# A change to a kernel

A Trainium2 kernel in raw Bass. Each change is traced through the code before it is run; then its result is given, and at the end why.

## The inputs

The reference program's inputs, by name, type and shape:

~~~text
L0_attn_a_x: float32 [2, 1024, 512]
L0_attn_a_w_qkv: float32 [1536, 512]
L0_attn_a_w_out: float32 [512, 512]
L0_attn_b_in_proj_w: float32 [2320, 512]
L0_attn_b_conv_w: float32 [1280, 1, 4]
L0_attn_b_conv_b: float32 [1280]
L0_attn_b_A_log: float32 [16]
L0_attn_b_D: float32 [16]
L0_attn_b_dt_bias: float32 [16]
L0_attn_b_norm_w: float32 [1024]
L0_attn_b_out_proj_w: float32 [512, 1024]
L0_ffn_gate_w: float32 [8, 512]
L0_ffn_w1: float32 [8, 704, 512]
L0_ffn_w2: float32 [8, 512, 352]
~~~

## The kernel

This version passes the check below. Parts that the changes do not touch are left out, as marked.

~~~python
from contextlib import ExitStack, contextmanager
import concourse.bass as bass
from concourse import mybir
F32 = mybir.dt.float32
BF16 = mybir.dt.bfloat16
F32R = mybir.dt.float32r
I32 = mybir.dt.int32
U32 = mybir.dt.uint32
ALU = mybir.AluOpType
ACT = mybir.ActivationFunctionType
AX = mybir.AxisListType
P = 128
BATCH, SEQ, D = 2, 1024, 512
ROWS = BATCH * SEQ
# ... lines 15 to 17 left out
KD = D // P
EPS = 1e-5
NEG = -1e30
HEADS, HD = 16, 32
HG = P // HD
WIN = P
EXPERTS, TOPK, INTER = 8, 2, 352
KI = -(-INTER // P)
LAST_I = INTER - (KI - 1) * P
SLOTS = -(-(TOPK * ROWS + EXPERTS * (P - 1)) // (2 * P)) * 2
SPARE = P
W1E = KD * 2 * INTER
W2E = KI * D
INNER, STATE, MHEADS, MHD, TAPS = 1024, 128, 16, 64, 4
BLK = 64
# ... lines 33 to 35 left out
WIN_COLS = 2 * INNER + 2 * STATE + MHEADS
class Chain:
    def __init__(self, eng, sem, turn=0, per_turn=0):
        self.eng, self.sem, self.turn, self.per_turn, self.n = eng, sem, turn, per_turn, 0
# ... lines 40 to 48 left out
def cut(arena, at, *shape):
    n = 1
    for s in shape:
        n *= s
    v = arena[:, at:at + n]
    if len(shape) == 2:
        v = v.rearrange("p (a b) -> p a b", b=shape[1])
    if len(shape) == 3:
        v = v.rearrange("p (a b c) -> p a b c", b=shape[1], c=shape[2])
    return v, at + n
def spread(ap, axis, n):
    v = ap.unsqueeze(axis)
    shape = list(v.shape)
    shape[axis] = n
    return v.broadcast_to(shape)
@contextmanager
def stage_semaphores(nc, tag):
    taken = []
    def sem(name):
        taken.append(nc.alloc_semaphore(name=f"{tag}_{name}"))
        return taken[-1]
# ... lines 70 to 72 left out
class Core:
    def __init__(self, nc, ctx):
        self.nc, self.ctx = nc, ctx
        self.bank = [ctx.enter_context(nc.psum_tensor(f"bank{i}", [P, 512], F32)) for i in range(8)]
        def sb(name, shape, dt=F32):
            return ctx.enter_context(nc.sbuf_tensor(name, shape, dt))
        self.pool_dma = {tag: [ctx.enter_context(nc.semaphore(f"{tag}_{name}"))
                               for name in ("gathered0", "gathered1", "added")] for tag in ("moe_a", "moe_b")}
# ... lines 81 to 83 left out
        self.zero = sb("zero", [P, 8])
# ... lines 85 to 92 left out
        self.before = sb("before", [P, P], BF16)
# ... lines 94 to 99 left out
        self.gate = sb("gate", [P, KD, EXPERTS])
        self.logits = sb("logits", [P, TILES, EXPERTS])
        self.keep = sb("keep", [P, TURNS_PER_BATCH])
        left = (nc.sbuf_bytes_remaining - 64) // 4 // 8 * 8
        self.arena_offset = -(-nc.sbuf_base // 32) * 32
        self.arena = sb("arena", [P, left])
        self.left = left
        self.w1_at, self.w2_at = 0, EXPERTS * W1E
# ... lines 108 to 114 stand in the diff
        self.w1 = self.arena[:, 0:EXPERTS * W1E]
        self.w2 = self.arena[:, self.w2_at:self.work_at]
class Scoring:
    def __init__(self, core, sem, xn_rows, rows_at, at):
        self.core, self.nc = core, core.nc
        self.xn_out = xn_rows[0:ROWS].rearrange("(t p) d -> t p d", p=P)
        self.xn, rows_at = cut(core.arena, rows_at, D)
        self.xnT, _ = cut(core.arena, rows_at, KD, P)
        self.st, at = cut(core.arena, at, 6)
        self.mv, at = cut(core.arena, at, 2)
        self.var_eps, at = cut(core.arena, at, 1)
        self.rstd, at = cut(core.arena, at, 1)
        self.end = at
# ... lines 128 to 139 left out
    def normalise(self, dve, n, x):
# ... lines 141 to 143 left out
        self.nc.vector.tensor_scalar(self.xn, x, self.mv[:, 0:1], self.rstd, ALU.subtract, ALU.mult)\
            .then_inc(self.xn_ready, 1)
    def store(self, sp, n):
        sp.wait_ge(self.xn_ready, n + 1)
        where = slice(n, n + 1) if isinstance(n, int) else bass.ds(n, 1)
        sp.dma_start(self.xn_out[where].rearrange("a p d -> p a d"), self.xn.unsqueeze(1)).then_inc(self.stored, 16)
    def turn(self, pe, n, bank):
        pe.wait_ge(self.xn_ready, n + 1)
        for k in range(KD):
            last = self.nc.tensor.transpose(bank[:, k * P:k * P + P], self.xn[:, k * P:k * P + P], self.core.ident[:])
        last.then_inc(self.turned, 1)
    def turned_out(self, act, n, bank):
        act.wait_ge(self.turned, n + 1)
        after(act, self.made, n)
        self.nc.scalar.activation(self.xnT, bank[:].rearrange("p (a b) -> p a b", b=P), ACT.Copy)\
            .then_inc(self.xnT_ready, 1)
    def product(self, pe, n, bank):
        pe.wait_ge(self.xnT_ready, n + 1)
        for k in range(KD):
            last = self.nc.tensor.matmul(bank[:, 0:EXPERTS], self.xnT[:, k], self.core.gate[:, k],
                                         start=(k == 0), stop=(k == KD - 1))
        last.then_inc(self.made, 1)
    def logits_out(self, dve, n, bank):
        dve.wait_ge(self.made, n + 1)
        self.nc.vector.nop(nofuse=True)
        where = slice(n, n + 1) if isinstance(n, int) else bass.ds(n, 1)
        self.nc.vector.tensor_copy(self.core.logits[:, where].rearrange("p t e -> p (t e)"), bank[:, 0:EXPERTS])\
            .then_inc(self.ready, 1)
def rounded(core, name, at, *shape):
    n = 1
    for s in shape:
        n *= s
    v = core.nc.alloc_sbuf_tensor_at(name, [P, n], F32R, offset=core.arena_offset + 4 * at).ap()
    return cut(v, 0, *shape)[0]
PASSES = ((0, 0), (1, 0), (0, 1))
def make_constants(core, spare_rows, w_qkv):
    nc = core.nc
    with stage_semaphores(nc, "const") as sem, ExitStack() as ctx:
# ... lines 182 to 185 left out
        def _(dve):
            for ap, value in ((core.zero, 0.0), (core.ident, 0.0), (core.identb, 0.0), (core.ones, 1.0),
# ... lines 188 to 192 left out
        def _(pool):
# ... lines 194 to 200 left out
            for b in range(2):
                rows = slice(b * BLK, (b + 1) * BLK)
                m = core.ssd_mask[rows]
                g(nc.gpsimd.affine_select(out=m, in_=m, compare_op=ALU.is_ge, fill=NEG, base=0,
                                          pattern=[[0, MHEADS // 2], [1, BLK]], channel_multiplier=-1))
                g(nc.gpsimd.affine_select(out=core.upto[rows], in_=core.ones[rows, 0:BLK], compare_op=ALU.is_ge,
# ... lines 207 to 230 left out
        def _(sp):
            sp.wait_ge(base_made, 1)
            for rows in spare_rows:
                sp.dma_start(rows, zero_rows).then_inc(zeroed, 16)
            sp.wait_ge(zeroed, 16 * len(spare_rows))
        @block.scalar
        def _(act):
            act.dma_start(core.wqkv, w_qkv).then_inc(core.w_qkv_in, 16)
def attention(core, x_in, x_out, xn_rows, w_out, gate, w1_dram, w2_dram, w2_tail):
    nc, bank = core.nc, core.bank
    arena, at = core.arena, core.att_work_at
    wqkv, wo = core.wqkv, core.wo
# ... lines 243 to 253 stand in the diff
    oT, at = cut(arena, at, KD, P)
    wv_high = rounded(core, "wv_high", at, KD, D)
    wv_parts = (wv_high, rounded(core, "wv_rest", core.att_at, KD, 3 * D)[:, :, 2 * D:3 * D])
    wo_parts = (rounded(core, "wo_high", at + KD * D, KD, D), rounded(core, "wo_rest", core.att_at + 3 * KD * D, KD, D))
    at += 2 * KD * D
# ... lines 259 to 261 left out
    xres, at = cut(arena, at, 2, D)
    st, at = cut(arena, at, 6)
    mv, at = cut(arena, at, 2)
    var_eps, at = cut(arena, at, 1)
    rstd, at = cut(arena, at, 1)
    nmax, at = cut(arena, at, HEADS)
    psum_p, at = cut(arena, at, HEADS)
    rinv, at = cut(arena, at, HEADS)
    scored_at = at
    score_banks = ((bank[2], bank[3]), (bank[4], bank[5]))
    with stage_semaphores(nc, "att") as sem, ExitStack() as ctx:
        x_loaded = [sem("x_loaded0"), sem("x_loaded1")]
        again_loaded = [sem("again_loaded0"), sem("again_loaded1")]
        experts_in, gate_in, w_out_in = sem("experts_in"), sem("gate_in"), sem("w_out_in")
        chains = [sem("chain_first"), sem("chain_loop"), sem("chain_last")]
        cleared = sem("cleared")
# ... lines 278 to 283 stand in the diff
        oT_ready = sem("oT_ready")
        sums_read, weights_ready = sem("sums_read"), sem("weights_ready")
        wv_split, wo_split = sem("wv_split"), sem("wo_split")
        x_split, o_split = sem("x_split"), sem("o_split")
        out_made, added, stored = sem("out_made"), sem("added"), sem("stored")
        scored = Scoring(core, sem, xn_rows, scored_at, scored_at + 2 * D)
        assert scored.end <= core.left, scored.end - core.left
        block = ctx.enter_context(nc.Block())
        @block.sync
        def _(sp):
            for par in range(2):
                sp.dma_start(x[:, par], x_in[par]).then_inc(x_loaded[par], 16)
            for par in range(2):
# ... lines 297 to 303 stand in the diff
                sp.wait_ge(added, t + 1)
                sp.dma_start(x_out[one(t)].rearrange("a p d -> p a d"), xo.unsqueeze(1)).then_inc(stored, 16)
            def load(t, par):
                sp.wait_ge(xn_ready, t - 1)
                sp.dma_start(x[:, par:par + 1], x_in[one(t)].rearrange("a p d -> p a d")).then_inc(x_loaded[par], 16)
# ... lines 309 to 320 left out
            for t in range(TILES - 4, TILES):
                store(t, t % 2)
                if t < TILES - 2:
                    load_again(t + 2, t % 2)
# ... lines 325 to 337 stand in the diff
            def split(whole, parts, done, count):
                nc.gpsimd.tensor_copy(parts[0], whole).then_inc(done, 1)
                pool.wait_ge(done, count + 1)
                nc.gpsimd.tensor_tensor(parts[1], whole, parts[0], ALU.subtract).then_inc(done, 1)
# ... lines 342 to 370 left out
        def _(dve):
# ... lines 372 to 379 left out
            def normalise(n, par):
                dve.wait_ge(rstd_ready, n + 1)
                after(dve, x_turned, n)
                nc.vector.tensor_scalar(xn, x[:, par], mv[:, 0:1], rstd, ALU.subtract, ALU.mult).then_inc(xn_ready, 1)
# ... lines 384 to 390 stand in the diff
                    after(dve, probs_ready, 4 * t)
                for pair in range(2):
                    last = nc.vector.tensor_reduce(
                        nmax[:, HG * g + 2 * pair:HG * g + 2 * pair + 2],
# ... lines 395 to 403 left out
            def weights_out(t, g):
                heads = slice(HG * g, HG * g + HG)
# ... lines 406 to 408 left out
                nc.vector.tensor_tensor(probs[:, g % 2], probs[:, g % 2], spread(rinv[:, heads], 2, 2 * P), ALU.mult)\
# ... lines 410 to 415 left out
            def step(link, t, par, turn, first=False, front=True, load=True):
# ... lines 417 to 421 left out
                    add_input(t - 1, 1 - par, turn if par else turn - 1)
                if not first:
                    dve.wait_ge(added, t)
                    scored.statistics(dve, link, xo)
# ... lines 426 to 431 stand in the diff
                    statistics(link, t + 2, par, turn + 1)
                if front:
                    keys_out(t + 1, 1 - par)
                if not first:
# ... lines 436 to 438 left out
                if front:
                    row_max(t + 1, 0)
                probs_out(t, 3)
                if front:
# ... lines 443 to 456 stand in the diff
            row_max(0, 1)
            step(link, 0, 0, 0, first=True)
            link = Chain(dve, chains[1], 0, 4)
            step(link, 1, 1, 0)
# ... lines 461 to 470 left out
            step(link, TILES - 1, 1, TURNS - 1, front=False, load=False)
# ... lines 472 to 477 left out
        def _(act):
            def by_chunk(v):
                return v.rearrange("p (a b) -> p a b", b=P)
            def rows_out(n):
                act.wait_ge(x_turned, n + 1)
                after(act, k_made, n)
                after(act, x_split, 2 * n)
                nc.scalar.activation(xnT, by_chunk(bank[0][:]), ACT.Copy).then_inc(xnT_ready, 1)
            def queries_out(n, par):
                act.wait_ge(q_made, n + 1)
# ... lines 488 to 496 stand in the diff
                nc.scalar.activation(v[:, par], bank[0][:], ACT.Copy).then_inc(v_ready, 1)
            def exponentials(t, g):
                act.wait_ge(max_ready, 4 * t + g + 1)
                after(act, sums_read, 4 * (t - 1) + g + 1)
                after(act, probs_turned, 8 * t + 2 * (g - 1))
                for r in range(HG):
                    h = HG * g + r
# ... lines 504 to 507 left out
            def o_out(t):
# ... lines 509 to 512 left out
                nc.scalar.activation(oT, by_chunk(bank[7][:]), ACT.Copy).then_inc(oT_ready, 1)
            def step(t, par, first=False, front=True):
# ... lines 515 to 519 left out
                if front:
                    rows_out(t + 1)
                exponentials(t, 2)
                if front:
                    queries_out(t + 1, 1 - par)
# ... lines 525 to 534 stand in the diff
            with act.Fori(1, TURNS - 1) as i:
                for par in range(2):
                    step(2 * i + par, par)
            step(TILES - 2, 0)
            step(TILES - 1, 1, front=False)
# ... lines 540 to 542 left out
        def _(pe):
            def turn_rows(n):
                pe.wait_ge(xn_ready, n + 1)
                after(pe, v_ready, n)
                for k in range(KD):
                    last = nc.tensor.transpose(bank[0][:, k * P:k * P + P], xn[:, k * P:k * P + P], core.ident[:])
                last.then_inc(x_turned, 1)
            def channels(n, first, free, done):
                pe.wait_ge(free, n + 1)
                for c in range(KD):
                    for k in range(KD):
                        last = nc.tensor.matmul(bank[0][:, c * P:c * P + P],
                                                wqkv[:, k, first + c * P:first + c * P + P], xnT[:, k],
                                                start=(k == 0), stop=(k == KD - 1))
# ... lines 557 to 559 left out
            def keys(n):
                channels(n, D, q_ready, k_made)
            def new_values(n):
                pe.wait_ge(k_ready, n + 1)
                pe.wait_ge(x_split, 2 * n + 2)
                for a, b in PASSES:
                    for k in range(KD):
                        last = nc.tensor.matmul(bank[0][:], x_parts[a][:, k], wv_parts[b][:, k],
                                                start=((a, b, k) == (0, 0, 0)), stop=((a, b) == PASSES[-1] and k == KD - 1))
                last.then_inc(v_made, 1)
            def scores(t, par, turn, g):
                if g == 0:
                    pe.wait_ge(q_ready, t + 1)
                    pe.wait_ge(k_ready, t + 1)
                after(pe, probs_ready, 4 * t + g - 1)
                for r in range(HG):
                    out = score_banks[g % 2][r // 2][:, (r % 2) * 2 * P:(r % 2 + 1) * 2 * P]
                    if par == 0:
                        which = 1 - (TURNS_PER_BATCH - turn % TURNS_PER_BATCH) // TURNS_PER_BATCH
                        mask = core.att_mask[:, bass.ds(which, 1)].rearrange("p a j -> p (a j)")
# ... lines 580 to 587 stand in the diff
                for half, b in ((0, 6), (1, 1)):
                    if g == 1 and half == 1:
                        after(pe, added, t)
                    if g == 2:
# ... lines 592 to 597 left out
            def values(t, g):
# ... lines 599 to 602 left out
                for s in range(2):
                    for r in range(HG):
                        h = HG * g + r
                        last = nc.tensor.matmul(bank[7][HD * r:HD * r + HD, g * P:g * P + P],
                                                v[:, s, h * HD:h * HD + HD], probsT[:, r // 2, 2 * (r % 2) + s],
                                                start=(s == 0), stop=(s == 1))
                last.then_inc(pv_made, 1)
            def output(t):
                pe.wait_ge(o_split, 2 * t + 2)
                for a, b in PASSES:
                    for k in range(KD):
                        last = nc.tensor.matmul(bank[1][:], o_parts[a][:, k], wo_parts[b][:, k],
                                                start=((a, b, k) == (0, 0, 0)), stop=((a, b) == PASSES[-1] and k == KD - 1))
                last.then_inc(out_made, 1)
            def step(t, par, turn, first=False, front=True):
                turn_probs(t, 0)
                scores(t, par, turn, 2)
                if front:
# ... lines 621 to 624 left out
                if front:
# ... lines 626 to 631 left out
                if front:
# ... lines 633 to 637 left out
                if front:
# ... lines 639 to 641 left out
                if front:
                    scores(t + 1, 1 - par, turn_next, 1)
                values(t, 3)
                if front:
# ... lines 646 to 662 left out
            step(TILES - 1, 1, TURNS - 1, front=False)
# ... lines 664 to 667 left out
def load_w1(core, eng, w1_dram, w1_of, done):
    for e in w1_of:
        eng.dma_start(core.w1[:, e * W1E:(e + 1) * W1E], w1_dram[:, e]).then_inc(done, 16)
def load_w2(core, eng, w2_dram, w2_tail, done):
    w2 = core.w2.rearrange("p (e k d) -> p e k d", e=EXPERTS, k=KI)
    eng.dma_start(w2[:, :, 0:KI - 1], w2_dram).then_inc(done, 16)
    eng.dma_start(w2[0:LAST_I, :, KI - 1], w2_tail).then_inc(done, 16)
def experts(core, tag, x_rows, xn_rows, w1_dram, w2_dram, w2_tail, w1_of, in_w):
    arena, at = core.arena, core.work_at
    index, at = cut(arena, at, SLOTS)
    weight, at = cut(arena, at, SLOTS)
    owner, at = cut(arena, at, SLOTS)
    index, owner = index.bitcast(U32), owner.bitcast(I32)
    with stage_semaphores(core.nc, tag) as sem:
        weights_in = sem("weights_in")
        sort_rows(core, sem, index, weight, owner, at, w1_dram, w2_dram, w2_tail, w1_of, weights_in)
        run_slots(core, tag, sem, x_rows, xn_rows, index, weight, owner, weights_in, 16 * (len(w1_of) + 2), in_w, at)
def sort_rows(core, sem, index, weight, owner, at, w1_dram, w2_dram, w2_tail, w1_of, weights_in):
    nc, bank, arena = core.nc, core.bank, core.arena
    E, T, K = EXPERTS, TILES, TOPK
    logits = core.logits
    best, at = cut(arena, at, T, 8)
    which, at = cut(arena, at, T, 8)
    which_f, at = cut(arena, at, T, K)
    chosen, at = cut(arena, at, K, T * E)
    both, at = cut(arena, at, (T + 1) * E)
    both = both.bitcast(BF16)[:, 0:(T + 1) * E].rearrange("p (t e) -> p t e", e=E)
    gap, at = cut(arena, at, T)
    gap_exp, at = cut(arena, at, T)
    den, at = cut(arena, at, T)
    w, at = cut(arena, at, K, T)
    need, at = cut(arena, at, E)
    need_i, at = cut(arena, at, E)
    slots_i, at = cut(arena, at, E)
    slots, at = cut(arena, at, E)
    end, at = cut(arena, at, E)
    start, at = cut(arena, at, E)
    place, at = cut(arena, at, T * E)
    picked, at = cut(arena, at, K, T * E)
    entry, at = cut(arena, at, K * T)
    entry_i, at = cut(arena, at, K * T)
    slot_i, at = cut(arena, at, K * T)
    spot_i, at = cut(arena, at, K * T)
    slot, at = cut(arena, at, K * T)
    spot, at = cut(arena, at, K * T)
    at_spot, at = cut(arena, at, K * T, P)
    by_slot, at = cut(arena, at, 3, K * T, SLOTS)
    empty, at = cut(arena, at, SLOTS)
    index_f, at = cut(arena, at, SLOTS)
    past, at = cut(arena, at, SLOTS, E)
    owner_f, at = cut(arena, at, SLOTS)
# ... lines 719 to 722 left out
    with nc.Block() as block:
        @block.sync
        def _(sp):
            load_w1(core, sp, w1_dram, w1_of, weights_in)
            load_w2(core, sp, w2_dram, w2_tail, weights_in)
        @block.vector
        def _(dve):
# ... lines 730 to 736 left out
            nc.vector.tensor_tensor(gap, best[:, :, 1], best[:, :, 0], ALU.subtract).then_inc(gap_ready, 1)
            link(nc.vector.tensor_copy(which_f, which.bitcast(U32)[:, :, 0:K]))
            for k in range(K):
                last = nc.vector.tensor_tensor(chosen[:, k].rearrange("p (t e) -> p t e", e=E),
                                               spread(core.count[:, 0:E], 1, T), spread(which_f[:, :, k], 2, E),
# ... lines 742 to 749 left out
            link(nc.vector.tensor_tensor(w[:, 1], gap_exp, w[:, 0], ALU.mult))
            dve.wait_ge(ranks_made, 1)
            link(nc.vector.tensor_scalar(need, bank[0][:, T * E:(T + 1) * E], float(P - 1), None, ALU.add))
# ... lines 753 to 755 left out
            link(nc.vector.tensor_tensor_scan(end, slots, core.zero[:, 0:E], 0.0, ALU.add, ALU.add))
            link(nc.vector.tensor_tensor(start, end, slots, ALU.subtract))
            link(nc.vector.tensor_scalar(start, start, float(P), None, ALU.mult))
            link(nc.vector.tensor_tensor(place.rearrange("p (t e) -> p t e", e=E),
                                         bank[0][:, 0:T * E].rearrange("p (t e) -> p t e", e=E),
                                         spread(start, 1, T), ALU.add))
            link(nc.vector.tensor_tensor(picked, chosen, spread(place, 1, K), ALU.mult))
# ... lines 763 to 768 left out
            for k in range(K):
                part = slice(k * T, (k + 1) * T)
                link(nc.vector.tensor_tensor(at_spot[:, part], spread(core.count[:], 1, T),
                                             spread(spot[:, part], 2, P), ALU.is_equal))
                link(nc.vector.tensor_tensor(by_slot[:, 2, part], spread(core.count[:, 0:SLOTS], 1, T),
                                             spread(slot[:, part], 2, SLOTS), ALU.is_equal))
                nc.vector.tensor_tensor(by_slot[:, 0, part], by_slot[:, 2, part], spread(core.rowid[:], 2, SLOTS),
                                        ALU.mult)
                nc.vector.tensor_tensor(by_slot[:, 1, part], by_slot[:, 2, part], spread(w[:, k], 2, SLOTS),
                                        ALU.mult).then_inc(tables_ready, 1)
            link(nc.vector.tensor_tensor(past, spread(core.count[:, 0:SLOTS], 2, E), spread(end, 1, SLOTS), ALU.is_ge))
            link(nc.vector.tensor_reduce(owner_f, past, AX.X, ALU.add))
            link(nc.vector.tensor_scalar(owner_f, owner_f, float(E - 1), None, ALU.min))
            link(nc.vector.tensor_copy(owner, owner_f))
            dve.wait_ge(lists_made, 1)
            link(nc.vector.tensor_scalar(empty, bank[1][:, 2 * SLOTS:3 * SLOTS], -1.0, 1.0, ALU.mult, ALU.add))
            link(nc.vector.scalar_tensor_tensor(out=index_f, in0=empty, scalar=core.spareid[:], in1=bank[1][:, 0:SLOTS],
                                                op0=ALU.mult, op1=ALU.add))
# ... lines 787 to 789 left out
        def _(act):
# ... lines 791 to 793 left out
        def _(pe):
# ... lines 795 to 797 left out
            for t in range(T):
                last = nc.tensor.matmul(bank[0][:, (t + 1) * E:(T + 1) * E].rearrange("p (t e) -> p t e", e=E),
                                        core.onesb[:], spread(both[:, t], 1, T - t), start=False, stop=(t == T - 1))
# ... lines 801 to 807 left out
def run_slots(core, tag, sem, x_rows, xn_rows, index, weight, owner, weights_in, weights_count, in_w, at):
    nc, bank, arena = core.nc, core.bank, core.arena
    rows, at = cut(arena, at, 2, D)
    rowsT, at = cut(arena, at, 2, KD * P)
    silu, at = cut(arena, at, 2, INTER)
    actT, at = cut(arena, at, 2, KI, P)
    y, at = cut(arena, at, 2, D)
    from_rows, at = cut(arena, at, 2)
    to_rows, at = cut(arena, at, 2)
    from_rows, to_rows = from_rows.bitcast(U32), to_rows.bitcast(U32)
    assert at <= core.w_in_at
    w1 = core.w1.rearrange("p (e n) -> p e n", e=EXPERTS)
    w2 = core.w2.rearrange("p (e n) -> p e n", e=EXPERTS)
# ... lines 821 to 827 left out
    with nc.Block() as block:
        @block.sync
        def _(sp):
            if in_w is not None:
                sp.wait_ge(rows_turned, 2)
                sp.dma_start(core.arena[:, core.w_in_at:core.left], in_w.rearrange("p k n -> p (k n)"))\
# ... lines 834 to 836 left out
        def _(pool):
            def gather(s, par):
# ... lines 839 to 843 left out
                nc.gpsimd.indirect_dma_start(
                    out=rows[:, par], out_offset=None, in_=xn_rows,
# ... lines 846 to 869 left out
        def _(act):
            def turned(s, par):
                act.wait_ge(rows_turned, s + 1)
                after(act, up_made, s - 1)
                nc.scalar.activation(rowsT[:, par], bank[0][:], ACT.Copy).then_inc(rowsT_ready, 1)
# ... lines 875 to 878 left out
            def result(s, par):
                act.wait_ge(y_made, s + 1)
                after(act, added, 16 * (s - 1))
                nc.scalar.activation(y[:, par], bank[6 + par][:], ACT.Copy).then_inc(y_ready, 1)
# ... lines 883 to 898 left out
        def _(dve):
            def product(s, par):
# ... lines 901 to 903 left out
                nc.vector.scalar_tensor_tensor(out=silu[:, par], in0=silu[:, par], scalar=weight[:, bass.ds(s, 1)],
                                               in1=bank[2 + 2 * par][:, 0:INTER], op0=ALU.mult, op1=ALU.mult)\
# ... lines 906 to 925 left out
        def _(pe):
            def turn(s, par, turn):
                pe.wait_ge(gathered[par], 16 * turn + 16)
                after(pe, rowsT_ready, s)
                for k in range(KD):
                    last = nc.tensor.transpose(bank[0][:, k * P:k * P + P], rows[:, par, k * P:k * P + P],
                                               core.ident[:])
                last.then_inc(rows_turned, 1)
            def up(s, par, part, e):
# ... lines 935 to 937 left out
                for k in range(KD):
                    at = (2 * k + part) * INTER
                    last = nc.tensor.matmul(bank[1 + 2 * par + part][:, 0:INTER], rowsT[:, par, k * P:k * P + P],
                                            w1[:, bass.ds(e, 1), at:at + INTER].rearrange("p a n -> p (a n)"),
                                            start=(k == 0), stop=(k == KD - 1))
# ... lines 943 to 951 left out
            def expert_of(s):
                return pe.value_load(owner[0:1, bass.ds(s, 1)], min_val=0, max_val=EXPERTS - 1)
# ... lines 954 to 987 left out
def mamba(core, x_in, x_out, xn_rows, out_w, conv_w, conv_b, a_log, d_skip, dt_bias, norm_w):
    nc, bank, arena = core.nc, core.bank, core.arena
    H = MHEADS
    halo = TAPS - 1
    at = core.mamba_at
    w_in, _ = cut(arena, core.w_in_at, KD, WIN_COLS)
    w_out, at = cut(arena, at, KY, D)
    taps, at = cut(arena, at, CB, TAPS)
    tap_bias, at = cut(arena, at, CB)
    norm, at = cut(arena, at, KY)
    a_row, at = cut(arena, at, H)
    d_row, at = cut(arena, at, H)
    dtb_row, at = cut(arena, at, H)
    x, at = cut(arena, at, 2, D)
    xres, at = cut(arena, at, 2, D)
    xn, at = cut(arena, at, D)
    xnT, at = cut(arena, at, KD, P)
    cin = []
    for par in range(2):
        c, at = cut(arena, at, CB, halo + P)
        cin.append(c)
    conv, at = cut(arena, at, CB, P)
    xc, at = cut(arena, at, 2, CB, P)
    zs, at = cut(arena, at, 2, INNER)
    decays, at = cut(arena, at, 2, H // 2, BLK)
    mixed, at = cut(arena, at, H, P)
    steps = core.halves
    xs_at = at
    xs, at = cut(arena, at, INNER)
    xskip, at = cut(arena, at, INNER)
    xdt, at = cut(arena, at, INNER)
    xlast, at = cut(arena, at, INNER)
    state, at = cut(arena, at, INNER)
    ysum, at = cut(arena, at, INNER)
    y, at = cut(arena, at, INNER)
    state_mid = y
    yT, at = cut(arena, at, KY, P)
    xo, at = cut(arena, at, D)
    b_rows, at = cut(arena, at, 2, STATE)
    st, at = cut(arena, at, 6)
    mv, at = cut(arena, at, 2)
    var_eps, at = cut(arena, at, 1)
    rstd, at = cut(arena, at, 1)
    u, at = cut(arena, at, H)
    mag, at = cut(arena, at, H)
    e_mag, at = cut(arena, at, H)
    ratio, at = cut(arena, at, H)
    ratio2, at = cut(arena, at, H)
    series, at = cut(arena, at, H)
    dt, at = cut(arena, at, 2, H)
    da, at = cut(arena, at, 2, H)
    da_parts, at = cut(arena, at, 2, H)
    sums, at = cut(arena, at, 4 * H)
    ncs, at = cut(arena, at, H)
    gap, at = cut(arena, at, H)
    to_end, at = cut(arena, at, H)
    exps, at = cut(arena, at, 3 * H)
    carried, at = cut(arena, at, H)
    squares, at = cut(arena, at, 1)
    mean_eps, at = cut(arena, at, 1)
    rinv, at = cut(arena, at, 1)
# ... lines 1049 to 1055 left out
    with stage_semaphores(nc, "mam") as sem, ExitStack() as ctx:
# ... lines 1057 to 1060 left out
        cleared, a_exp, a_ready = sem("cleared"), sem("a_exp"), sem("a_ready")
# ... lines 1062 to 1077 left out
        scored = Scoring(core, sem, xn_rows, xs_at, scored_at)
# ... lines 1079 to 1082 left out
        def by_chunk(v):
            return v.rearrange("p (a b) -> p a b", b=P)
        @block.sync
        def _(sp):
# ... lines 1087 to 1123 left out
        def _(pool):
            for zeros in (b_rows, mixed):
                nc.gpsimd.memset(zeros, 0.0).then_inc(cleared, 1)
# ... lines 1127 to 1162 left out
            pool.wait_ge(cleared, 5)
# ... lines 1164 to 1177 left out
        def _(dve):
            def layer_norm(link, n, par, turn):
# ... lines 1180 to 1186 left out
                nc.vector.tensor_scalar(xn, x[:, par], mv[:, 0:1], rstd, ALU.subtract, ALU.mult).then_inc(xn_ready, 1)
            def time_steps(link, n, par):
# ... lines 1189 to 1201 left out
                link(nc.vector.scalar_tensor_tensor(out=series, in0=series, scalar=1.0, in1=ratio,
                                                    op0=ALU.add, op1=ALU.mult))
                link(nc.vector.tensor_scalar(u, u, 0.0, None, ALU.max))
                link(nc.vector.scalar_tensor_tensor(out=dt[:, par], in0=series, scalar=2.0, in1=u,
                                                    op0=ALU.mult, op1=ALU.add))
                nc.vector.tensor_tensor(da[:, par], dt[:, par], a_row, ALU.mult).then_inc(da_ready, 1)
# ... lines 1208 to 1211 left out
                nc.vector.tensor_tensor(da_parts[:, 1], da[:, par], da_parts[:, 0], ALU.subtract)\
                    .then_inc(parts_ready, 1)
            def halo_in(link, n, par, keep):
                after(dve, cin_ready, 3 * n)
                link(nc.vector.tensor_scalar(cin[par][:, :, 0:halo], cin[1 - par][:, :, P:P + halo], keep, None,
                                             ALU.mult))
            def convolve(link, n, par, part):
                dve.wait_ge(cin_ready, 3 * n + part + 1)
                dve.wait_ge(tap_ready, 3 * n + part + 1)
                for k in range(halo):
                    for c in range(parts[part].start, parts[part].stop):
                        last = nc.vector.scalar_tensor_tensor(out=conv[:, c], in0=cin[par][:, c, k:k + P],
                                                              scalar=taps[:, c, k:k + 1], in1=conv[:, c],
                                                              op0=ALU.mult, op1=ALU.add)
# ... lines 1226 to 1230 left out
            def turned_out(t):
                dve.wait_ge(y_turned, t + 1)
                after(dve, out_made, t)
                for half in range(2):
                    part = slice(4 * half, 4 * half + 4)
                    last = nc.vector.tensor_tensor(yT[:, part], by_chunk(bank[5 + half][:]),
                                                   spread(norm[:, part], 2, P), ALU.mult)
                last.then_inc(yT_ready, 1)
                dve.wait_ge(squares_ready, t + 1)
                nc.vector.tensor_scalar(mean_eps, squares, 1.0 / INNER, EPS, ALU.mult, ALU.add).then_inc(mean_ready, 1)
            def put_out(t, par, turn):
# ... lines 1242 to 1245 left out
                nc.vector.scalar_tensor_tensor(out=xo, in0=bank[7][:], scalar=rinv, in1=xres[:, par],
                                               op0=ALU.mult, op1=ALU.add).then_inc(added, 1)
            def step(link, t, turn, par, before, front):
# ... lines 1249 to 1251 left out
                link(nc.vector.tensor_scalar(ncs, sums[:, CS:CS + H], -1.0, None, ALU.mult))
# ... lines 1253 to 1259 left out
                nc.vector.tensor_tensor(by_head(xdt), by_head(xs), spread(dt[:, par], 2, MHD), ALU.mult)\
# ... lines 1261 to 1263 left out
                nc.vector.tensor_scalar(carried, exps[:, H:2 * H], keep, None, ALU.mult).then_inc(carried_ready, 1)
                if front:
# ... lines 1266 to 1273 left out
                for g in range(2):
                    dve.wait_ge(decays_ready, 2 * t + g + 1)
                    heads = slice(g * H // 2, (g + 1) * H // 2)
                    for rows in blocks:
                        nc.vector.tensor_tensor(mixed[rows, heads, rows], decays[rows, g],
                                                spread(small[rows, BC:BC + BLK], 1, H // 2), ALU.mult)\
# ... lines 1280 to 1286 left out
                for half in range(2):
                    part = slice(half * 512, half * 512 + 512)
                    heads = slice(half * H // 2, (half + 1) * H // 2)
# ... lines 1290 to 1294 left out
                    link(nc.vector.tensor_tensor(by_head(state[:, part]), by_head(state_mid[:, part]),
                                                 spread(exps[:, 2 * H:3 * H][:, heads], 2, MHD), ALU.mult))
# ... lines 1297 to 1299 left out
                if front:
                    convolve(link, t + 1, 1 - par, 1)
                    convolve(link, t + 1, 1 - par, 2)
                for half, b in ((0, 3), (1, 4)):
                    part = slice(half * 512, half * 512 + 512)
                    heads = slice(half * H // 2, (half + 1) * H // 2)
                    dve.wait_ge(yo_made, 2 * t + half + 1)
                    nc.vector.tensor_tensor(by_head(ysum[:, part]), by_head(bank[b][:]),
                                            spread(exps[:, heads], 2, MHD), ALU.mult).then_inc(yo_read, 1)
                dve.wait_ge(yd_made, 2 * t + 2)
                dve.wait_ge(yo_read, 2 * t + 2)
                for half in range(2):
                    part = slice(half * 512, half * 512 + 512)
# ... lines 1313 to 1318 left out
                nc.vector.tensor_tensor(y, ysum, zs[:, par], ALU.mult).then_inc(y_ready, 1)
                if before:
                    scored.logits_out(dve, t - 1, small)
            for zeros in (cin[0], cin[1], state):
                nc.vector.memset(zeros, 0.0).then_inc(cleared, 1)
            link = Chain(dve, chains[0])
            layer_norm(link, 0, 0, 0)
            dve.wait_ge(cleared, 5)
            dve.wait_ge(rows_here, 96)
            dve.wait_ge(a_exp, 1)
            nc.vector.tensor_scalar(a_row, a_row, -1.0, None, ALU.mult).then_inc(a_ready, 1)
# ... lines 1330 to 1359 left out
        def _(act):
            def rows_out(n):
                act.wait_ge(x_turned, n + 1)
                after(act, front_made, 5 * n)
                nc.scalar.activation(xnT, by_chunk(bank[0][:]), ACT.Copy).then_inc(xnT_ready, 1)
            def conv_in(n, par, part):
# ... lines 1366 to 1369 left out
                nc.scalar.activation(cin[par][:, c, halo:halo + P],
                                     by_chunk(part_banks[part][:, 0:(c.stop - c.start) * P]), ACT.Copy)\
                    .then_inc(cin_ready, 1)
                act.wait_ge(cin_ready, 3 * n + part + 1)
                for c in range(parts[part].start, parts[part].stop):
                    last = nc.scalar.activation(conv[:, c], cin[par][:, c, halo:halo + P], ACT.Copy,
# ... lines 1376 to 1406 left out
            def step(t, par, before, front):
                if front:
# ... lines 1409 to 1411 left out
                nc.scalar.activation(sums, small[:, CS:CS + 4 * H], ACT.Copy).then_inc(sums_ready, 1)
# ... lines 1413 to 1420 left out
                for half in range(2):
                    nc.scalar.activation(xs[:, half * 512:half * 512 + 512], bank[3 + half][:], ACT.Copy)\
                        .then_inc(xs_ready, 1)
                after(act, st_made, 4 * t)
                for b, rows in enumerate(blocks):
                    nc.scalar.activation(b_rows[rows, b], small[rows, BROWS:BROWS + P], ACT.Copy).then_inc(b_ready, 1)
# ... lines 1427 to 1431 left out
                if front:
# ... lines 1433 to 1436 left out
                if front:
# ... lines 1438 to 1443 left out
                if front:
# ... lines 1445 to 1447 left out
            act.wait_ge(cleared, 5)
# ... lines 1449 to 1467 left out
        def _(pe):
            def turn_rows(n):
                pe.wait_ge(xn_ready, n + 1)
                after(pe, z_ready, 2 * n - 1)
                for k in range(KD):
                    last = nc.tensor.transpose(bank[0][:, k * P:k * P + P], xn[:, k * P:k * P + P], core.ident[:])
                last.then_inc(x_turned, 1)
            def channels(n, part):
# ... lines 1476 to 1481 left out
                for j, c in enumerate(range(parts[part].start, parts[part].stop)):
                    at = INNER + c * P
                    for k in range(KD):
                        last = nc.tensor.matmul(part_banks[part][:, j * P:j * P + P],
                                                w_in[:, k, at:at + P], xnT[:, k], start=(k == 0), stop=(k == KD - 1))
                if part == 0:
                    for k in range(KD):
                        last = nc.tensor.matmul(bank[1][:, DT:DT + H], xnT[:, k], w_in[:, k, INNER + XBC:WIN_COLS],
                                                start=(k == 0), stop=(k == KD - 1))
                last.then_inc(front_made, 1)
            def gate_rows(n, half):
                pe.wait_ge(cin_ready, 3 * n + 2 + half)
                for k in range(KD):
                    last = nc.tensor.matmul(bank[half][:], xnT[:, k], w_in[:, k, half * 512:half * 512 + 512],
                                            start=(k == 0), stop=(k == KD - 1))
# ... lines 1497 to 1506 left out
            def scan_rows(t, par):
# ... lines 1508 to 1516 left out
                for rows in blocks:
                    last = nc.tensor.matmul(small[rows, BC:BC + BLK], B[:, rows], C[:, rows], start=True, stop=True)
# ... lines 1519 to 1561 left out
            def from_states(t, par):
                C = xc[:, par, KY + 1]
                for half, b in ((0, 3), (1, 4)):
                    pe.wait_ge(state_ready, 2 * t + half + 1)
                    for rows, held in zip(blocks, (state_mid, state)):
                        last = nc.tensor.matmul(bank[b][rows, :], C[:, rows], held[:, half * 512:half * 512 + 512],
                                                start=True, stop=True)
                    last.then_inc(yo_made, 1)
            def step(t, par, before, front):
                if front:
# ... lines 1572 to 1575 left out
                if front:
# ... lines 1577 to 1583 left out
                if front:
                    channels(t + 1, 1)
                block_states(t)
                if front:
# ... lines 1588 to 1593 left out
                if front:
# ... lines 1595 to 1597 left out
                if front:
# ... lines 1599 to 1604 left out
            pe.wait_ge(cleared, 5)
# ... lines 1606 to 1618 left out
def hybrid_block(nc, x, w_qkv, w_out, in_w, conv_w, conv_b, a_log, d_skip, dt_bias, norm_w, out_w, gate, w1, w2, w2_tail, out):
    def tiles(rows):
        return rows[0:ROWS].rearrange("(t p) d -> t p d", p=P)
    with ExitStack() as ctx:
        core = Core(nc, ctx)
        mid = nc.dram_tensor("mid_rows", (ROWS + SPARE, D), F32).ap()
        xn_rows = nc.dram_tensor("normalised_rows", (ROWS + SPARE, D), F32).ap()
# ... lines 1626 to 1632 stand in the diff
    import numpy as _np
    return _np.ascontiguousarray(w.T.reshape(-1, 128, w.shape[0]).transpose(1, 0, 2))
def kernel(**inputs):
    import numpy as _np
# ... lines 1637 to 1641 left out
    n_e, two_i, d = w1.shape
    inner = w2.shape[2]
    whole = inner // 128 * 128
    w1 = w1.transpose(2, 0, 1).reshape(d // 128, 128, n_e, two_i).transpose(1, 2, 0, 3).reshape(128, n_e, -1)
    w2 = w2.transpose(2, 0, 1)
    taps = a["L0_attn_b_conv_w"].shape[2]
    laid = {
# ... lines 1649 to 1651 left out
        "in_w": _by_partition(a["L0_attn_b_in_proj_w"]),
# ... lines 1653 to 1661 left out
        "w2": w2[:whole].reshape(whole // 128, 128, n_e, d).transpose(1, 2, 0, 3),
        "w2_tail": w2[whole:],
# ... lines 1664 to 1666 left out
    for name, v in laid.items():
        v = _np.ascontiguousarray(v)
        arrays[f"in_{name}_dram"] = v
        args.append(nc.dram_tensor(f"in_{name}_dram", v.shape, _mybir.dt.from_np(v.dtype), kind="ExternalInput").ap())
    rows = laid["x"].shape[0]
    args.append(nc.dram_tensor("out_dram", (rows + 128, d), _mybir.dt.float32, kind="ExternalOutput").ap())
    hybrid_block(nc, *args)
    r = _run(nc, [arrays], core_ids=[0])
    return r.results[0]["out_dram"][:rows].reshape(a["L0_attn_a_x"].shape)
~~~

## The check

Each version is built for the chip and then run in the instruction-level simulator with its race detector on. The run must end, and the outputs must be finite and agree with the reference within bounds. A version can fail by a data race, a semaphore race, a deadlock, NaN or inf, wrong values, a read of memory that it has not written, or a refusal by the build. The simulator fills memory that was never written with NaN and refuses most reads of bytes that still belong to an earlier tile.

## Change 1, to the kernel above

~~~diff
--- before.py
+++ after.py
@@ -108,7 +108,8 @@
         self.work_at = self.w2_at + EXPERTS * W2E
         self.mamba_experts = 4
         self.mamba_at = self.mamba_experts * W1E
-        self.att_at = self.w2_at
+        self.att_experts = 6
+        self.att_at = self.att_experts * W1E
         self.w_in_at = left - KD * WIN_COLS
         self.wqkv, self.att_work_at = cut(self.arena, self.att_at, KD, 3 * D)
         self.wo, self.att_work_at = cut(self.arena, self.att_work_at, KD, D)
@@ -243,11 +244,11 @@
     x, at = cut(arena, at, 2, D)
     xn, at = cut(arena, at, D)
     xnT, at = cut(arena, at, KD, P)
-    qz = []
-    for par in range(2):
-        q, at = cut(arena, at, HG, KD, P)
-        qz.append(q)
-    kT, at = cut(arena, at, KD, 2, P)
+    q_parts = [[rounded(core, f"q{par}_{part}", at + (2 * par + part) * HG * KD * P, HG, KD, P) for part in range(2)]
+               for par in range(2)]
+    at += 4 * HG * KD * P
+    k_parts = [rounded(core, f"k_{part}", at + part * KD * 2 * P, KD, 2 * P) for part in range(2)]
+    at += 2 * KD * 2 * P
     v, at = cut(arena, at, 2, D)
     probs, at = cut(arena, at, 2, HG, 2 * P)
     probsT, at = cut(arena, at, 2, 4, P)
@@ -278,6 +279,7 @@
         var_ready, rstd_ready, xn_ready = sem("var_ready"), sem("rstd_ready"), sem("xn_ready")
         x_turned, xnT_ready = sem("x_turned"), sem("xnT_ready")
         q_made, k_made, v_made = sem("q_made"), sem("k_made"), sem("v_made")
+        q_high_ready, k_high_ready = sem("q_high_ready"), sem("k_high_ready")
         q_ready, k_ready, v_ready = sem("q_ready"), sem("k_ready"), sem("v_ready")
         scores_made, max_ready, probs_ready = sem("scores_made"), sem("max_ready"), sem("probs_ready")
         probs_turned, probsT_ready, pv_made = sem("probs_turned"), sem("probsT_ready"), sem("pv_made")
@@ -297,7 +299,7 @@
                 sp.dma_start(xres[:, par], x_in[par]).then_inc(again_loaded[par], 16)
             sp.dma_start(core.gate[:], gate).then_inc(gate_in, 16)
             sp.dma_start(wo, w_out).then_inc(w_out_in, 16)
-            load_w1(core, sp, w1_dram, range(EXPERTS), experts_in)
+            load_w1(core, sp, w1_dram, range(core.att_experts), experts_in)
             def one(t):
                 return slice(t, t + 1) if isinstance(t, int) else bass.ds(t, 1)
             def store(t, par):
@@ -325,13 +327,11 @@
                 scored.store(sp, t)
             sp.wait_ge(stored, 16 * TILES)
             sp.wait_ge(scored.stored, 16 * TILES)
-            sp.wait_ge(experts_in, 16 * EXPERTS)
+            sp.wait_ge(experts_in, 16 * core.att_experts)
         @block.gpsimd
         def _(pool):
-            nc.gpsimd.memset(qz[0], 0.0).then_inc(cleared, 1)
-            nc.gpsimd.memset(qz[1], 0.0).then_inc(cleared, 1)
-            nc.gpsimd.memset(kT, 0.0).then_inc(cleared, 1)
-            nc.gpsimd.memset(v, 0.0).then_inc(cleared, 1)
+            for zeros in (*q_parts[1], v):
+                nc.gpsimd.memset(zeros, 0.0).then_inc(cleared, 1)
             def norm_power(n):
                 pool.wait_ge(var_ready, n + 1)
                 nc.gpsimd.tensor_tensor(rstd, var_eps, core.mhalf[:], ALU.pow).then_inc(rstd_ready, 1)
@@ -384,7 +384,19 @@
             def keys_out(n, par):
                 dve.wait_ge(k_made, n + 1)
                 after(dve, scores_made, 4 * n)
-                nc.vector.tensor_copy(kT[:, :, par], bank[0][:].rearrange("p (a b) -> p a b", b=P)).then_inc(k_ready, 1)
+                whole = bank[0][:].rearrange("p (a b) -> p a b", b=P)
+                high, rest = (part[:, :, par * P:par * P + P] for part in k_parts)
+                nc.vector.tensor_copy(high, whole).then_inc(k_high_ready, 1)
+                dve.wait_ge(k_high_ready, n + 1)
+                nc.vector.tensor_tensor(rest, whole, high, ALU.subtract).then_inc(k_ready, 1)
+            def queries_rest(n, par):
+                dve.wait_ge(q_high_ready, n + 1)
+                for r in range(HG):
+                    rows = slice(HD * r, HD * r + HD)
+                    last = nc.vector.scalar_tensor_tensor(
+                        out=q_parts[par][1][rows, r], in0=bank[0][rows, :].rearrange("p (a b) -> p a b", b=P),
+                        scalar=float(HD) ** -0.5, in1=q_parts[par][0][rows, r], op0=ALU.mult, op1=ALU.subtract)
+                last.then_inc(q_ready, 1)
             def row_max(t, g):
                 dve.wait_ge(scores_made, 4 * t + g + 1)
                 if g == 0:
@@ -426,6 +438,8 @@
                 probs_out(t, 1)
                 if not first:
                     scored.normalise(dve, t - 1, xo)
+                if front:
+                    queries_rest(t + 1, 1 - par)
                 row_max(t, 3)
                 weights_out(t, 2)
                 if load:
@@ -443,14 +457,17 @@
                     row_max(t + 1, 1)
                 if load:
                     normalise(t + 2, par)
-            dve.wait_ge(cleared, 4)
             link = Chain(dve, chains[0])
             statistics(link, 0, 0, 0)
             normalise(0, 0)
+            for zeros in (*q_parts[0], *k_parts):
+                nc.vector.memset(zeros, 0.0).then_inc(cleared, 1)
             statistics(link, 1, 1, 0)
             dve.wait_ge(wv_split, 1)
             nc.vector.tensor_tensor(wv_parts[1], wqkv[:, :, 2 * D:3 * D], wv_parts[0], ALU.subtract)\
                 .then_inc(wv_split, 1)
+            dve.wait_ge(cleared, 7)
+            queries_rest(0, 0)
             keys_out(0, 0)
             normalise(1, 1)
             row_max(0, 0)
@@ -488,9 +505,9 @@
                 after(act, scores_made, 4 * (n - 1))
                 for r in range(HG):
                     rows = slice(HD * r, HD * r + HD)
-                    last = nc.scalar.activation(qz[par][rows, r], by_chunk(bank[0][rows, :]), ACT.Copy,
+                    last = nc.scalar.activation(q_parts[par][0][rows, r], by_chunk(bank[0][rows, :]), ACT.Copy,
                                                 scale=float(HD) ** -0.5)
-                last.then_inc(q_ready, 1)
+                last.then_inc(q_high_ready, 1)
             def new_values_out(n, par):
                 act.wait_ge(v_made, n + 1)
                 after(act, pv_made, 4 * n)
@@ -525,10 +542,10 @@
                 exponentials(t, 3)
                 if not first:
                     scored.turned_out(act, t - 1, bank[6])
-            act.wait_ge(cleared, 4)
             rows_out(0)
             act.wait_ge(core.w_qkv_in, 16)
             nc.scalar.activation(wv_parts[0], wqkv[:, :, 2 * D:3 * D], ACT.Copy).then_inc(wv_split, 1)
+            act.wait_ge(cleared, 7)
             queries_out(0, 0)
             for par in range(2):
                 step(par, par, first=(par == 0))
@@ -580,8 +597,9 @@
                     else:
                         mask = core.att_mask[:, 2]
                     nc.tensor.matmul(out, core.identb[:], mask, start=True, stop=False)
-                    last = nc.tensor.matmul(out, qz[par][:, r, g], kT[:, g].rearrange("p a j -> p (a j)"),
-                                            start=False, stop=True)
+                    for a, b in PASSES:
+                        last = nc.tensor.matmul(out, q_parts[par][a][:, r, g], k_parts[b][:, g],
+                                                start=False, stop=((a, b) == PASSES[-1]))
                 last.then_inc(scores_made, 1)
             def turn_probs(t, g):
                 pe.wait_ge(weights_ready, 4 * t + g + 1)
@@ -1626,7 +1644,7 @@
         weights = (w1, w2, w2_tail)
         make_constants(core, [rows[ROWS:ROWS + SPARE] for rows in (mid, xn_rows, out)], w_qkv)
         attention(core, tiles(x), tiles(mid), xn_rows, w_out, gate, *weights)
-        experts(core, "moe_a", mid, xn_rows, *weights, range(0), in_w)
+        experts(core, "moe_a", mid, xn_rows, *weights, range(core.att_experts, EXPERTS), in_w)
         mamba(core, tiles(mid), tiles(out), xn_rows, out_w, conv_w, conv_b, a_log, d_skip, dt_bias, norm_w)
         experts(core, "moe_b", out, xn_rows, *weights, range(core.mamba_experts, EXPERTS), None)
 def _by_partition(w):
~~~

### Trace

1. Hunks in order.
- Core: `att_experts = 6`; `att_at` moves from `w2_at` to `6 * W1E`.
- Attention buffers: `qz` and `kT` become F32R `q_parts` and `k_parts`.
- Semaphores: `q_high_ready` and `k_high_ready` are added.
- SP: `load_w1` covers range(6), with a final wait of 16 * 6.
- Pool: clears `q_parts[1]` and `v`.
- DVE: `keys_out` makes two writes; `queries_rest` is new and reads bank 0.
- DVE step: `queries_rest(t + 1, 1 - par)` goes before `row_max(t, 3)`.
- DVE prologue: four memsets, a wait for `cleared` 7, and `queries_rest(0, 0)`.
- ACT: writes the high part and increments `q_high_ready`; its `cleared` wait moves and becomes 7.
- PE: three score matmuls replace one.
- Top level: moe_a loads experts 6 and 7.

2. Space. W1E = 4 * 2 * 352 = 2816 words, so `att_at` goes from 22528 to 16896 and frees 5632 words. The q buffers grow from 2 * 4 * 4 * 128 = 4096 to 4 * 2048 = 8192. The k buffers grow from 1024 to 2048. Growth is 5120, so everything behind k ends 512 words lower than before. It fits if the old layout fitted.

3. Overlap of views. `at + (2 * par + part) * HG * KD * P` gives offsets 0, 2048, 4096 and 6144, each 2048 long, and `at += 4 * HG * KD * P` skips 8192. The k parts sit at 0 and 1024, and `at += 2 * KD * 2 * P` skips 2048. They are disjoint, and every start is a multiple of 4 bytes. `wv_rest` and `wo_rest` are expressed from `core.att_at`, so they move with `wqkv` and `wo`.

4. Do weight loads land on attention memory? During attention, experts 0 to 5 fill words 0 to 16896, and `wqkv` starts at exactly 16896. There is no overlap. Experts 6 and 7 share words with `wqkv`, but `sort_rows` loads them in a later block. SP ends attention on `16 * core.att_experts` = 96, which is six DMAs of 16.

5. Are all eight experts present in moe_a? `range(core.att_experts, EXPERTS)` issues two w1 loads plus two w2 loads into `weights_in`, for a total of 64. `16 * (len(w1_of) + 2)` is 64 as well. moe_b still reloads 4 to 7, and mamba starts at 4 * W1E, so experts 0 to 3 survive. The wait on the total is in left-out lines, but its argument tracks the length.

6. `cleared`. Pool clears `q_parts[1]` (2) and `v` (1), which makes 3. DVE clears `q_parts[0]` (2) and `k_parts` (2), which makes 4. Only the full total of 7 is awaited, by ACT before `queries_out(0, 0)` and by DVE before `queries_rest(0, 0)`. No partial value is used. The first ACT write of `v` comes later in ACT order, so it is covered too. `rows_out(0)` and the `wv_parts[0]` copy now run before the wait; they touch `xnT` and `wv_high`, neither of which is cleared here.

7. Can the prologue hang? DVE gives `var_ready`, Pool finishes three memsets and then makes rstd, DVE normalises row 0, issues its memsets and goes on. `wv_split` 1 comes from ACT after `rows_out(0)`, which needs only row 0 turned. ACT then needs `cleared` 7, and DVE has issued its four memsets before waiting on `wv_split`. No cycle.

8. Bank 0 for queries, n = 0: PE makes q; ACT waits `q_made` 1, writes four quadrants and increments `q_high_ready` on the last. ScalarE is strict FIFO. DVE waits `q_high_ready` 1, reads the same quadrants of bank 0 and increments `q_ready` on its last instruction. PE's `keys` passes `q_ready` as `free`, so it overwrites bank 0 only after DVE's read. ACT and DVE therefore never read bank 0 together, which PSUM rules (as the Trainium skill's PSUM page gives them) would make a collision. `scores` also waits `q_ready`, so both parts are there.

9. Bank 0 for keys: DVE copies `high`, waits `k_high_ready` n + 1, subtracts and increments `k_ready`. The wait matters, since the Trainium skill's VectorE page says the drain does not protect a same-engine read after write. It is present. `new_values` waits `k_ready` before it reuses bank 0.

10. Reuse in a middle trip, n = 5: ACT writes `q_parts[1][0]` after `scores_made` 16, so tile 3, the last reader of parity 1, is finished. DVE's rest write comes behind `q_high_ready` 6 and inherits this. `keys_out(5)` waits `scores_made` 20, so tile 4 has finished with both key halves. Last front trip: t = 14 makes n = 15, and `front=False` at tile 15 skips `queries_rest`. There are sixteen calls against sixteen `queries_out`.

11. Can the new DVE position hang a steady step? `queries_rest(t + 1)` needs ACT's `queries_out(t + 1)`, which sits after `exponentials(t, 2)`. That needs `max_ready` 4t + 3 and `probs_turned` 8t + 2. `row_max(t, 3)` follows `queries_rest`, so the group 2 maximum is presumably earlier, in left-out lines. ACT does `exponentials(t, 3)` only after `queries_out`, so ACT puts no later maximum in front. PE's query products would close a cycle if they stood behind `turn_probs(t, 2)`, since `weights_out(t, 2)` follows. Those PE lines are left out, and no printed line shows such an order. `keys_out(t + 1)` already followed on this queue.

12. Operand rules. In `scalar_tensor_tensor`, in0 is PSUM and in1 is SBUF: one PSUM tensor, one SBUF tensor, both starting at 32r like the output. In `keys_out`, `whole` is PSUM and `high` SBUF. Shapes: `[rows, r]` is [32, 4, 128], equal to the bank view; `high` is [128, 4, 128]. Pool touches no PSUM. F32R outputs of copy, activation and subtract already occur in the wv split. The memsets of F32R views are a new form; the Trainium skill does not say whether the dtype is allowed there.

13. Arithmetic. high = rounded(scale * q) and rest = scale * q - high. PASSES gives hh, rest * high and high * rest, dropping only rest * rest. The mask matmul holds the sole `start=True`, and `stop` falls on (0, 1). The stationary operand is [128, 128], the moving operand [128, 256] and the output 256 columns, half a bank. `k_parts[b][:, g]` keeps column order par * 128 + j, as `kT` did.

14. Never-written bytes. The off-quadrant rows of all four q parts are zeroed. At tile 0 the parity 1 key half is zero from the memset, and its first reader waits `q_ready` 1, which comes after `cleared` 7.

15. Weighing. No printed line shows a fault. The riskiest new access is DVE's second read of bank 0 in `queries_rest`, closed by `dve.wait_ge(q_high_ready, n + 1)` and by `q_ready` now coming from DVE. What remains is a hang through the left-out PE order, or a refusal of an F32R memset. The forecast is a pass.

Verdict before the run: it passes the check (chance of passing: 74 in 100).

### Result

The version was refused by the build.

~~~text
AssertionError: memset: ap has dtype dt.float32r, which MEMSET cannot write (the compiler back end fails NEFF generation with NCC_IXCG864, an ISA check); memset a float32 bitcast of the access pattern instead, ap.bitcast(dt.float32), which fills it with the constant's float32 bits (a float32r matmul truncates the low 12 mantissa bits of whatever the tile holds)
  line 1691, in kernel: hybrid_block(nc, *args)
  line 1646, in hybrid_block: attention(core, tiles(x), tiles(mid), xn_rows, w_out, gate, *weights)
  line 331, in attention: @block.gpsimd
  line 334, in _: nc.gpsimd.memset(zeros, 0.0).then_inc(cleared, 1)
~~~

## Trying a fix

The message says that MEMSET cannot write `dt.float32r`, and its trace ends at line 334, Pool's `nc.gpsimd.memset(zeros, 0.0)`. Change 1 made the loop there run over `(*q_parts[1], v)`. `rounded` allocates each q part as F32R and `cut` only reshapes it, so the first `zeros` is refused; `v`, cut from the F32 arena, is allowed. Step 12 left this dtype open, and step 15 named a refusal as a remaining risk. DVE's new loop over `(*q_parts[0], *k_parts)` makes the same slip four times. A repair can write the same zero bytes through a float32 view. Bitcasting at the memsets alone does that and keeps the F32R tensors for the rounding copies and the matmuls, with the seven `cleared` increments unchanged.

~~~diff
--- before.py
+++ after.py
@@ -331,5 +331,5 @@
         @block.gpsimd
         def _(pool):
-            for zeros in (*q_parts[1], v):
+            for zeros in (*(part.bitcast(F32) for part in q_parts[1]), v):
                 nc.gpsimd.memset(zeros, 0.0).then_inc(cleared, 1)
             def norm_power(n):
@@ -462,5 +462,5 @@
             normalise(0, 0)
             for zeros in (*q_parts[0], *k_parts):
-                nc.vector.memset(zeros, 0.0).then_inc(cleared, 1)
+                nc.vector.memset(zeros.bitcast(F32), 0.0).then_inc(cleared, 1)
             statistics(link, 1, 1, 0)
             dve.wait_ge(wv_split, 1)
~~~

All six F32R memsets now write float32 views, and zero has the same bits in both dtypes. Extents, addresses and the total of 7 on `cleared` stay, so no space or count moves. The bitcast keeps the element size, as `which.bitcast(U32)` already does on a view with two free dimensions. The refusal came before any run, so a hang through the left-out PE order around `queries_rest`, or a race, could still show. A pass is the likelier outcome. Chance of passing: 83 in 100.

The patched version passed the check.

The pass confirms that float32 views of the F32R tiles are accepted and that `cleared` still totals 7; the patched version was not run on a chip. The patch cures the fault: the same bytes get the same zeros, and nothing of the change is given up. The Pool and DVE hunks were run together, so neither is proven alone. The run also showed no hang from the left-out PE order. No printed memset is left to mend.

## Why change 1 failed

The rule that decides the case comes from the build's message: a memset's output must not be float32r. The dtype of the access pattern counts, not the value written, so even a zero is refused, while a float32 view of the same bytes is accepted.

Before the change, `qz`, `kT` and `v` were all cuts of the F32 arena, so every clearing write in the attention stage met the rule without a bitcast. The refused version yields no program.

The trace in hindsight. Step 12 reached the exact place and left it open: "The memsets of F32R views are a new form". Step 15 then ranked it as a residue and forecast a pass, so an unproven operand was treated as probably legal. Its sentence "No printed line shows a fault" is false: the Pool loop over `(*q_parts[1], v)` and the DVE loop over `(*q_parts[0], *k_parts)` are printed, and so is the F32R dtype in `rounded`.

Step 12 also said that F32R outputs of copy, activation and subtract already occur in the wv split. That is slightly wrong: the printed wv split has only an `ACT.Copy` activation and a DVE subtract, while the `tensor_copy` stands in Pool's `split`, whose callers are left out. Evidence from such instructions says nothing for memset. The printed code showed the difference: no printed memset in the starting kernel writes a `rounded` view.

Steps 6, 7 and 14 counted the memsets as executed. Their total of 7 is right as arithmetic and holds in the patched version, but six of the seven were memsets of float32r views, so the zeroing that step 14 relied on could not be built as written. The sizes in steps 2 and 3 recount correctly.

To carry over. When a change moves a buffer from F32 to F32R, check every instruction that writes it, the clearing ones included, against that dtype. MEMSET cannot write float32r, and a legal copy or activation into such a view does not vouch for a memset.
